# Edge-conditioned graph network layers with batch normalization and a node prediction

A Trainium2 kernel in raw Bass, and a series of changes to it. Each change is traced through the code, then its result is given.

Each layer walks G groups of 25 tiles of 128 edges. Some source rows arrive by indirect DMA, and the rest are picked by PE with the one-hot `low_hot`, which ACT builds in `compare_keys` in two halves per group. DVE multiplies the rows by edge features into `xw`, PE sums up to four blocks per round into one of the two `p_z` banks, ACT copies the round to `z`, and PE moves it into `p_zT` and `p_zxT` in `bank[2]` with a matmul against `merge`. ACT copies those to `zT` and `zxT`, PE forms the messages of up to five rounds in `p_agg`, also in `bank[2]`, and DVE adds them into `agg`. Every engine runs its own program, and only counted semaphores order them.

## The inputs

The reference program's inputs, by name, type and shape:

~~~text
x: float32 [12500, 16]
src: int32 [400000]
dst: int32 [400000]
edge_attr_8: float32 [400000, 8]
L0_gnn_edge_w: float32 [3, 8, 256]
L0_gnn_edge_b: float32 [3, 256]
L0_gnn_root_w: float32 [3, 16, 16]
L0_gnn_root_b: float32 [3, 16]
L0_gnn_bn_gamma: float32 [2, 16]
L0_gnn_bn_beta: float32 [2, 16]
L0_gnn_pred_w: float32 [16, 16]
L0_gnn_pred_b: float32 [16]
~~~

## The kernel

This version passes the check below. Parts that the changes do not touch are left out, as marked.

~~~python
from contextlib import ExitStack
import concourse.bass as bass
from concourse import mybir
P = 128
ALU = mybir.AluOpType
ACT = mybir.ActivationFunctionType
AX_X = mybir.AxisListType.X
F32 = mybir.dt.float32
F32R = mybir.dt.float32r
I16 = mybir.dt.int16
I32 = mybir.dt.int32
U8 = mybir.dt.uint8
TILES = 25
RUN = 5
BLOCKS = TILES // RUN
PICKS = (10, 10, 11)
MOST = max(PICKS)
FOLD = 4
FINE = 28
ROWS = 448
PASSES = 2 * FOLD - 1
BANKS = 4
SLOTS = 5
PAIR = 2
GANG = 4
SPAN = 100
SHIFTS = 4
QUAD = 4
MERGE_AT = 3
SEND_AT = 8
HALF = MOST - 5
KEYS = 3
TURNS = 3
BREATH = 7
TRIPLE = 3
WIN = 32
FAR_WIN = 112
NODE_P = 125
ROOM = 4
SUB = 4
EPS = 1e-5
CREDIT = SLOTS
def gnn_kernel(nc, x, src, dst, edge_attr, edge_w, edge_b, root_w, root_b, gamma, beta, pred_w, pred_b, out):
    N, D = x.shape
    E, F = edge_attr.shape
    L = edge_w.shape[0]
    FD = F * D
    GE = P * TILES
    G = E // GE
    BODIES = G // SLOTS
    PER = N // NODE_P
    CHUNKS = PER // SUB
    CN = NODE_P * SUB
    NB = G * BLOCKS
    R = -(-NB // GANG)
    QROUNDS = QUAD * BLOCKS // GANG
    FAR = -(-N // FAR_WIN)
    assert E == G * GE and G == BODIES * SLOTS and FD == P and D * (F + 1) <= 512
    assert GANG * WIN == P and QROUNDS * SPAN <= 512 and NB == BLOCKS * G
    assert N == NODE_P * PER and PER == CHUNKS * SUB and CHUNKS % SLOTS == 0 and CN <= 512
    SELW = FINE * D
    HALF_P = P // 2
    PLACES = FINE * ROWS
    assert SELW <= 512 and PLACES >= N and 2 * ROWS == PASSES * P
    table = nc.dram_tensor("node_table", [PLACES, D], F32, kind="Internal").ap()
    keys = nc.dram_tensor("edge_keys", [G, MOST * P], I16, kind="Internal").ap()
    def picks(g):
        return PICKS[g % len(PICKS)]
    def fetches(g):
        return TILES - picks(g)
    def first_pick(g):
        return MOST - picks(g)
    def parts(g):
        return slice(first_pick(g), HALF), slice(HALF, MOST)
    def total(of, k):
        return k // G * sum(map(of, range(G))) + sum(map(of, range(k % G)))
    def picks_before(k):
        return total(picks, k)
    def blocks_of(a, tail=""):
        return a.rearrange(f"(n p j) {tail} -> n p j {tail}", p=P, j=RUN)
    src_b, dst_b, ea_b = blocks_of(src), blocks_of(dst), blocks_of(edge_attr, "f")
    with ExitStack() as ctx:
        def sb(name, shape, dt=F32):
            return ctx.enter_context(nc.sbuf_tensor(name, shape, dt))
        def ps(name, shape):
            return ctx.enter_context(nc.psum_tensor(name, shape, F32))
        def sem(name):
            return ctx.enter_context(nc.semaphore(name))
        idx = [sb(f"idx{u}", [P, TILES - min(PICKS)], I32) for u in range(SLOTS)]
        ea = [sb(f"ea{u}", [P, TILES, F]) for u in range(SLOTS)]
        WIDTH = D + FD
# ... lines 92 to 96 left out
        x_far = xbig[:, 0:RUN * WIDTH].rearrange("p (a b) -> p a b", b=WIDTH)
        hot = [sb("hot0", [P, TILES, WIN])]
        hot += [rows_room[:, i * TILES * WIN:(i + 1) * TILES * WIN].rearrange("p (t w) -> p t w", w=WIN)
                for i in range(TRIPLE - 1)]
        h_room = sb("h_room", [P, ROOM * SUB * NODE_P])
# ... lines 102 to 113 left out
        NODES = FOLD * SELW
# ... lines 115 to 122 left out
        KEYED = MOST * P
        USED = max(PER * D, NODES)
# ... lines 125 to 129 left out
        SOURCES = (BLOCKS - BLOCKS // 2) * RUN * P
        assert N + WIN < 1 << 15 and src_at + SOURCES + KEYED <= TRIPLE * TILES * WIDTH
        src_rows = xbig[0:G, src_at:src_at + SOURCES].bitcast(I32)
        by_tile = src_rows.rearrange("g (a p j) -> g a j p", a=SOURCES // (RUN * P), j=RUN)
# ... lines 134 to 162 left out
        eps = sb("eps", [P, 1])
        z = [sb(f"z{i}", [P, D + FD]) for i in range(PAIR)]
        zT = sb("zT", [P, QROUNDS, SPAN])
        zxT = sb("zxT", [D, QROUNDS, SPAN])
        low_c = sb("low_c", [G, BLOCKS])
        ones = sb("ones", [P, P])
# ... lines 169 to 176 left out
        bn_r = sb("bn_r", [D, 1])
        bn_a = sb("bn_a", [D, 1])
        bn_t = sb("bn_t", [D, 1])
        bn_b = sb("bn_b", [D, 1])
        bn_diag = sb("bn_diag", [D, 2 * D])
        far_idx, far_ea, far_rel = (
            distance[i][:].rearrange("p a b -> p (a b)").bitcast(dt)[:, 0:n]
            for i, dt, n in ((0, I32, RUN), (1, F32, RUN * F), (2, F32, RUN)))
        far_ea = far_ea.rearrange("p (j f) -> p j f", f=F)
        far_hot = spread[:].rearrange("p a b c -> p (a b c)")[:, 0:RUN * FAR_WIN].rearrange("p (j w) -> p j w", w=FAR_WIN)
        far_z = z[0][0:FAR_WIN, :]
        far_zT = zT[:].rearrange("p q w -> p (q w)")[:, 0:FAR_WIN]
        far_zxT = zxT[:].rearrange("p q w -> p (q w)")[:, 0:FAR_WIN]
        far_col = sb("far_col", [P, 1])
        far_col_i = sb("far_col_i", [P, 1], I32)
        bank = [ps(f"bank{i}", [P, 512]) for i in range(8)]
        QUADS = -(-G // QUAD)
        p_z = [bank[i][:, 0:D + FD] for i in range(PAIR)]
        p_zT = [bank[2][:, i * 2 * SPAN:i * 2 * SPAN + SPAN] for i in range(PAIR)]
        p_zxT = [bank[2][0:D, i * 2 * SPAN + SPAN:(i + 1) * 2 * SPAN] for i in range(PAIR)]
        assert PAIR * 2 * SPAN <= 512
        p_agg = [bank[2][q % GANG * WIN:q % GANG * WIN + D, q // GANG * SPAN:(q // GANG + 1) * SPAN]
                 for q in range(QROUNDS)]
        p_far, p_far_agg = bank[0][0:FAR_WIN, 0:D + FD], bank[1][0:D, 0:FAR_WIN]
        p_farT, p_farxT = bank[2][:, 0:FAR_WIN], bank[2][0:D, FAR_WIN:2 * FAR_WIN]
        p_sel = [bank[3 + i][:, 0:SELW] for i in range(BANKS)]
        p_t = [bank[i][0:NODE_P, 0:SUB * D].rearrange("p (m d) -> p m d", d=D) for i in range(TURNS)]
        WIDE = TILES * F
        assert PAIR * WIDE + FAR_WIN <= 512
        p_ea = [bank[7][:, i * WIDE:(i + 1) * WIDE].rearrange("p (j f) -> p j f", f=F) for i in range(PAIR)]
        p_col = bank[7][:, PAIR * WIDE:PAIR * WIDE + FAR_WIN]
        p_norm = bank[6][0:NODE_P, 0:2 * D]
        p_r = [bank[i][0:D, 0:CN].rearrange("d (m p) -> d m p", m=SUB) for i in range(TURNS, 2 * TURNS)]
        p_root = [bank[TURNS + i // GANG][i % GANG * WIN:i % GANG * WIN + D, 0:CN].rearrange("d (m p) -> d m p", m=SUB)
                  for i in range(2 * GANG)]
        s_const = sem("const_loaded")
        s_dst = sem("dst_loaded")
        s_iota = sem("iota_done")
        s_v = sem("vector_step")
        s_base = sem("base_step")
# ... lines 217 to 250 left out
        s_low = sem("low_onehot_ready")
        s_pick = sem("tile_picked")
        s_taken = sem("pick_taken")
        s_mask = sem("masks_ready")
# ... lines 255 to 261 left out
        s_merge = sem("merge_onehot_ready")
        s_z = sem("round_copied")
        s_T = sem("sums_transposed")
        s_zT = sem("transposed_copied")
        s_mm = sem("messages_ready")
        s_add = sem("messages_added")
        s_x = sem("x_loaded")
        s_out = sem("output_written")
# ... lines 270 to 283 left out
        def chunk_of(c):
            return agg[:, 0:N].rearrange("d (p m) -> d m p", m=PER)[:, bass.ds(c * SUB, SUB), :]
        def run_of(c):
            return agg[:, c * CN:(c + 1) * CN].rearrange("d (m p) -> d m p", m=SUB)
        def bodies(eng):
            for b in range(BODIES):
                yield b, b == 0, b == BODIES - 1
        def node_chunks(eng, n0):
            for c in range(CHUNKS):
                yield c, c % SLOTS, n0 + c
        def rounds_done(g):
            return R if g == G - 1 else BLOCKS * (g + 1) // GANG
        def rounds_of(g):
            return range(rounds_done(g - 1) if g else 0, rounds_done(g))
        def stepped(k):
            return k // G * R + rounds_done(k % G)
        def summed(k):
            return k // G * R + -(-(k % G + 1) * BLOCKS // GANG)
        def quad_rounds(q):
            return range(q * QROUNDS, min((q + 1) * QROUNDS, R))
        def landed(eng, layer, g):
            done = sum(fetches(i) for i in range(g % SLOTS, g + 1, SLOTS))
            every = sum(fetches(i) for i in range(g % SLOTS, G, SLOTS))
            eng.wait_ge(s_gath[g % SLOTS], (layer * every + done) * 16)
        def ends_quad(g):
            return g % QUAD == QUAD - 1 or g == G - 1
        def apart(eng):
            eng.sem_inc(s_mark, 1)
        def farthest(eng):
            eng.wait_ge(s_flag, 1)
            return eng.value_load(far_i[0:1, 0:1], min_val=0, max_val=N + WIN)
        @block.sync
        def _(sp):
# ... lines 317 to 325 left out
            def write_table(layer):
                sp.wait_ge(s_rows, layer + 1)
                sp.dma_start(table[0:N, :].rearrange("(p m) d -> p m d", m=PER), rows).then_inc(s_table, 16)
                sp.wait_ge(s_table, layer * 16 + 16)
                sp.wait_ge(s_padw, 16)
                by_row = table.rearrange("(r f) d -> r (f d)", f=FINE)
                whole = (FOLD - 1) * P
                sp.dma_start(nodes_raw[:, 0:FOLD - 1, :, :].rearrange("p k f d -> p k (f d)"),
                             by_row[0:whole, :].rearrange("(k p) x -> p k x", p=P)).then_inc(s_nload, 16)
                for i in range(2):
                    sp.dma_start(nodes_raw[i * HALF_P:(i + 1) * HALF_P, FOLD - 1, :, :].rearrange("p f d -> p (f d)"),
                                 by_row[whole:ROWS, :]).then_inc(s_nload, 16)
            def load_far(layer):
                with sp.Fori(0, NB) as n:
                    sp.wait_ge(s_fgo, layer * NB + n + 1)
                    sp.dma_start(far_idx, src_b[bass.ds(n, 1), :, :].rearrange("n p j -> (n p) j")).then_inc(s_fload, 16)
                    sp.dma_start(far_ea, ea_b[bass.ds(n, 1), :, :, :].rearrange("n p j f -> (n p) j f")
                                 ).then_inc(s_fload, 16)
            def load_edges(layer, b, u):
                sp.wait_ge(s_prod, layer * G + b * SLOTS + (u + 1))
                n = (b * SLOTS + u) * BLOCKS
                blocks = (TILES - min(PICKS)) // RUN
                sp.dma_start(idx[u][:].rearrange("p (a j) -> p a j", j=RUN),
                             src_b[n:n + blocks, :, :].rearrange("a p j -> p a j")).then_inc(s_idx[u], 16)
                sp.dma_start(ea[u][:].rearrange("p (a j) f -> p a (j f)", j=RUN),
                             ea_b[n:n + BLOCKS, :, :, :].rearrange("a p j f -> p a (j f)")).then_inc(s_idx[u], 16)
            def load_keys(layer, b, u):
                sp.wait_ge(s_keyd, 16)
                sp.wait_ge(s_low, (layer * G + b * SLOTS) * 2 + (2 * u + 2 * CREDIT - 2))
                g = b * SLOTS + u
                sp.dma_start(key[u % KEYS][:, first_pick(g):MOST, :].rearrange("p t e -> p (t e)"),
                             keys[g:g + 1, first_pick(g) * P:MOST * P].to_broadcast([P, picks(g) * P])).then_inc(s_key[u], 16)
            AHEAD = 2
            def load_others(layer):
                for u in range(AHEAD, SLOTS):
                    load_keys(layer, 0, u)
                for b in range(1, BODIES):
                    for u in range(SLOTS):
                        load_edges(layer, b, u)
                        load_keys(layer, b, u)
                far = farthest(sp)
                with sp.If(far > WIN - 1):
                    load_far(layer)
                sp.sem_inc(s_mark, 1)
# ... lines 370 to 397 left out
            def gather_far(layer):
                with pool.Fori(0, NB) as n:
                    pool.wait_ge(s_fload, (layer * NB + n) * 32 + 32)
                    apart(pool)
                    for j in range(RUN):
                        pool.indirect_dma_start(
                            out=x_far[:, j, 0:D], out_offset=None, in_=table[:, :],
                            in_offset=bass.IndirectOffsetOnAxis(ap=far_idx[:, j:j + 1], axis=0),
                        ).then_inc(s_fgath, 16)
# ... lines 407 to 430 left out
        def _(dve):
            steps = [0]
            def step(ins):
                steps[0] += 1
                ins.then_inc(s_v, 1)
                dve.wait_ge(s_v, steps[0])
# ... lines 437 to 475 left out
            def cells(of, tiles, j):
                return of[:, tiles, :].rearrange("g (a j) p -> g a j p", j=j)
# ... lines 478 to 492 left out
            for c in range(-(-MOST // GANG)):
                some = min(GANG, MOST - c * GANG)
                dve.wait_ge(s_fineT, c + 1)
                nc.vector.tensor_copy(fine[:, :, c * GANG:c * GANG + some].rearrange("p g t -> p t g"),
                                      bank[c][:, 0:some * G].rearrange("p (t g) -> p t g", g=G)).then_inc(s_fine, 1)
            dve.wait_ge(s_dst, 32)
            step(nc.vector.tensor_copy(dst_at, dst_at.bitcast(I32)))
# ... lines 500 to 532 left out
            def set_weights(layer):
                nc.vector.tensor_copy(w_now[:], w_all[:, bass.ds(layer, 1), :].rearrange("p l o -> p (l o)"))
                nc.vector.tensor_copy(eb_now[:], eb_all[:, bass.ds(layer, 1), :].rearrange("p l o -> p (l o)"))
                nc.vector.tensor_copy(rw_now[:], rw_all[:, bass.ds(layer, 1), :].rearrange("p l o -> p (l o)")
                                      ).then_inc(s_w, 1)
            def root_sums(layer):
                for c, u, n in node_chunks(dve, layer * 2 * CHUNKS):
                    dve.wait_ge(s_root, n + (1 + CREDIT))
                    nc.vector.tensor_scalar(run_of(c), p_root[c % len(p_root)], rb_all[:, bass.ds(layer, 1)], None,
                                            ALU.add).then_inc(s_node, 1)
                dve.wait_ge(s_node, (layer * 2 + 1) * CHUNKS + CREDIT)
                apart(dve)
            def segments_far(layer):
                with dve.Fori(0, NB) as n:
# ... lines 547 to 549 left out
                    nc.vector.tensor_scalar(far_rel, dst_rel[:, bass.ds(n, 1), :].rearrange("p n j -> p (n j)"),
                                            float(FAR_WIN - WIN), None, ALU.add).then_inc(s_fv, 1)
                    nc.vector.tensor_scalar(far_col[:], base_f[:, bass.ds(n, 1)], float(WIN - FAR_WIN), None,
                                            ALU.add).then_inc(s_fv, 1)
# ... lines 554 to 573 left out
            def onehots(buf, rel):
                _, tiles, wide = buf.shape
                return nc.vector.tensor_tensor(
                    buf, p_col[:, 0:wide].unsqueeze(1).to_broadcast([P, tiles, wide]),
                    rel.unsqueeze(2).to_broadcast([P, tiles, wide]), ALU.is_equal)
            def products(buf, rows_of, features):
                tiles = buf.shape[1]
                xj = rows_of.unsqueeze(2).to_broadcast([P, tiles, F, D])
                ef = features.unsqueeze(3).to_broadcast([P, tiles, F, D])
                return nc.vector.tensor_tensor(
                    buf[:, :, D:D + FD].rearrange("p j (f d) -> p j f d", d=D), xj, ef, ALU.mult)
# ... lines 585 to 598 left out
            def compare_targets(layer, b, u):
                k = layer * G + b * SLOTS + u
                if k >= TRIPLE:
                    dve.wait_ge(s_round, summed(k - TRIPLE))
                n = (b * SLOTS + u) * BLOCKS
                onehots(hot[(b * SLOTS + u) % TRIPLE][:], dst_rel[:, n:n + BLOCKS, :].rearrange("p n j -> p (n j)")).then_inc(s_hot, 1)
            def set_masks(layer, b, u):
                k = layer * G + b * SLOTS + u
                g = b * SLOTS + u
                here = slice(first_pick(g), MOST)
                n = picks(g)
                if k > 1:
                    dve.wait_ge(s_taken, picks_before(k - 1))
                nc.vector.tensor_tensor(
                    mask[k % PAIR][:, here, :], p_col[:, 0:FINE].unsqueeze(1).to_broadcast([P, n, FINE]),
                    fine[:, g, here].unsqueeze(2).to_broadcast([P, n, FINE]),
                    ALU.is_equal).then_inc(s_mask, 1)
            def take_picks(layer, b, u, half):
                k = layer * G + b * SLOTS + u
                part = parts(k % G)[half]
                t0, t1 = part.start, part.stop
                before = picks_before(k)
                dve.wait_ge(s_mask, k + 1)
                dve.wait_ge(s_xg, k * 2 + half)
                for t in range(t0, t1):
                    n = before + t - first_pick(k % G)
                    dve.wait_ge(s_pick, n + 1)
                    nc.vector.tensor_tensor(
                        spread[:, t - t0, :, :],
# ... lines 628 to 632 left out
            def multiply_picked(layer, b, u):
                k = layer * G + b * SLOTS + u
                dve.wait_ge(s_ea, k + 1)
                dve.wait_ge(s_xg, k * 2 + 2)
                if k >= TRIPLE:
                    dve.wait_ge(s_round, summed(k - TRIPLE))
                taken = slice(fetches(k % G), TILES)
                products(xw[k % TRIPLE][:, taken, :], xg[u][:, taken, :], p_ea[k % PAIR][:, taken, :])
            def multiply_fetched(layer, b, u):
                k = layer * G + b * SLOTS + u
                landed(dve, layer, b * SLOTS + u)
                here = slice(0, fetches(k % G))
                products(xw[k % TRIPLE][:, here, :], xg[u][:, here, :],
                         p_ea[k % PAIR][:, here, :]).then_inc(s_prod, 1)
            def set_merges(layer, g):
                for r in rounds_of(g):
                    n = layer * R + r
                    if n >= SHIFTS:
                        dve.wait_ge(s_T, n - SHIFTS + 1)
                    nc.vector.tensor_scalar(merge[r % SHIFTS][:], p_col[:, 0:SPAN], slide[:, r:r + 1], None,
                                            ALU.is_equal).then_inc(s_merge, 1)
            def read_bases(rounds):
                return [dve.value_load(base_i[0:1, r:r + 1], min_val=0, max_val=N - 1) for r in rounds]
            def add_quad(layer, q, bases):
                rounds = quad_rounds(q)
                dve.wait_ge(s_mm, layer * QUADS + q + 1)
                for r, base in zip(rounds, bases):
                    here = agg[:, bass.ds(base, SPAN)]
                    dve.wait_ge(s_add, layer * R + r + CREDIT)
                    nc.vector.tensor_tensor(here, here, p_agg[r % QROUNDS], ALU.add).then_inc(s_add, 1)
            def copy_features(layer, b, u):
                body = layer * BODIES + b + u // SLOTS
                k = layer * G + b * SLOTS + u
                u = u % SLOTS
                dve.wait_ge(s_idx[u], body * 32 + 32)
                dve.wait_ge(s_prod, k + CREDIT - 1)
                nc.vector.tensor_copy(p_ea[k % PAIR], ea[u][:]).then_inc(s_ea, 1)
            def segments(layer):
                copy_features(layer, 0, 0)
# ... lines 672 to 695 left out
                add_quad(layer, QUADS - 1, read_bases(quad_rounds(QUADS - 1)))
                dve.wait_ge(s_add, layer * R + (R + CREDIT))
                apart(dve)
                far = farthest(dve)
# ... lines 700 to 708 left out
            BN_STEPS = 6
            for layer in range(L - 1):
                segments(layer)
                taken = [0]
                def link(ins):
                    taken[0] += 1
                    ins.then_inc(s_v, 1)
                    dve.wait_ge(s_v, layer * BN_STEPS + (steps[0] + taken[0]))
# ... lines 717 to 733 left out
                dve.wait_ge(s_norm, layer + 1)
                dve.wait_ge(s_node, (layer * 2 + 2) * CHUNKS + CREDIT)
                apart(dve)
                scale, shift = (p_norm[:, i * D:(i + 1) * D].unsqueeze(1).to_broadcast([NODE_P, PER, D])
                                for i in range(2))
                link(nc.vector.tensor_tensor(rows, rows, scale, ALU.mult))
                link(nc.vector.tensor_tensor(rows, rows, shift, ALU.add))
                assert taken[0] == BN_STEPS
                nc.vector.tensor_scalar(rows, rows, 0.0, None, ALU.max).then_inc(s_rows, 1)
                compare_targets(layer + 1, 0, 0)
# ... lines 744 to 748 left out
            for c, u, n in node_chunks(dve, (2 * L - 1) * CHUNKS):
                dve.wait_ge(s_root, n + (1 + CREDIT))
                nc.vector.tensor_tensor(rows[:, bass.ds(c * SUB, SUB), :], p_t[u % TURNS],
                                        x_nm[:, bass.ds(c * SUB, SUB), :], ALU.add).then_inc(s_node, 1)
            dve.wait_ge(s_node, 2 * L * CHUNKS + CREDIT)
            nc.vector.tensor_tensor(rows, rows, pb[:].unsqueeze(1).to_broadcast([NODE_P, PER, D]),
                                    ALU.add).then_inc(s_rows, 1)
        @block.scalar
        def _(act):
# ... lines 758 to 763 left out
            for cb in range(CHUNKS // SLOTS):
# ... lines 765 to 767 left out
                for u in range(SLOTS):
                    c = cb * SLOTS + u
                    nc.scalar.activation(stage[u], rows[:, bass.ds(c * SUB, SUB), :], ACT.Copy).then_inc(s_stage, 1)
                for u in range(SLOTS):
                    c = cb * SLOTS + u
                    act.wait_ge(s_chT, cb * SLOTS + (u + 1))
                    nc.scalar.activation(chunk_of(c), p_r[u % TURNS], ACT.Copy).then_inc(s_first, 1)
            act.wait_ge(s_first, CHUNKS)
            def normed(number, function=ACT.Relu, chunk=run_of, **norm):
                for c, u, n in node_chunks(act, number * CHUNKS):
                    act.wait_ge(s_root, n + 1)
                    nc.scalar.activation(hT[u][:], chunk(c), function, **norm).then_inc(s_hT, 1)
            normed(0)
            def copy_rounds(layer, g):
                for r in rounds_of(g):
                    n = layer * R + r
                    act.wait_ge(s_round, n + 1)
                    if n >= PAIR:
                        act.wait_ge(s_T, n - PAIR + 1)
                    nc.scalar.activation(z[r % PAIR][:], p_z[r % PAIR], ACT.Copy).then_inc(s_z, 1)
            def copy_transposed(layer, rounds):
                if rounds:
                    act.wait_ge(s_T, layer * R + rounds[-1] + 1)
                for r in rounds:
                    n = layer * R + r
                    if r % QROUNDS == 0 and n:
                        act.wait_ge(s_mm, layer * QUADS + r // QROUNDS)
                    nc.scalar.activation(zT[:, r % QROUNDS, :], p_zT[n % PAIR], ACT.Copy)
                    nc.scalar.activation(zxT[:, r % QROUNDS, :], p_zxT[n % PAIR], ACT.Copy).then_inc(s_zT, 1)
            def copy_segments_far(layer):
                with act.Fori(0, NB) as n:
                    with act.Fori(0, FAR) as w:
                        m = (layer * NB + n) * FAR + w
                        act.wait_ge(s_fseg, m + 1)
                        nc.scalar.activation(far_z, p_far, ACT.Copy).then_inc(s_fz, 1)
                        act.wait_ge(s_fT, m + 1)
                        nc.scalar.activation(far_zT, p_farT, ACT.Copy)
                        nc.scalar.activation(far_zxT, p_farxT, ACT.Copy).then_inc(s_fzT, 1)
            def compare_keys(layer, b, u, half, between=None):
                body = layer * BODIES + b + u // SLOTS
                k = layer * G + b * SLOTS + u
                u = u % SLOTS
                tiles = parts(k % G)[half]
                act.wait_ge(s_key[u], body * 16 + 16)
                before = k * (4 * FOLD) + half * 2 * FOLD
                act.wait_ge(s_dist, before + 1)
                for f in range(FOLD):
                    nc.scalar.activation(distance[f][:, 0:tiles.stop - tiles.start, :], key[u % KEYS][:, tiles, :], ACT.Abs,
                                         bias=low_id[:, f:f + 1]).then_inc(s_dist, 1)
                if between is not None:
                    between()
                if k:
                    act.wait_ge(s_pick, picks_before(k - 1) + parts((k - 1) % G)[half].stop - first_pick((k - 1) % G))
                for f in range(FOLD):
                    act.wait_ge(s_dist, before + f + 2)
                    nc.scalar.activation(low_hot[:, f, tiles, :], distance[f][:, 0:tiles.stop - tiles.start, :], ACT.Relu,
                                                bias=one[:], scale=-1.0).then_inc(s_dist, 1)
                act.wait_ge(s_dist, before + 2 * FOLD + 1)
                act.sem_inc(s_low, 1)
            def copy_picked_rows(layer, b, u):
                k = layer * G + b * SLOTS + u
                act.wait_ge(s_xg, k * 2 + 2)
                if k >= TRIPLE:
                    act.wait_ge(s_round, summed(k - TRIPLE))
                taken = slice(fetches(k % G), TILES)
                nc.scalar.activation(xw[k % TRIPLE][:, taken, 0:D], xg[u][:, taken, :], ACT.Copy).then_inc(s_xc, 1)
            def copy_fetched_rows(layer, b, u):
                k = layer * G + b * SLOTS + u
                landed(act, layer, b * SLOTS + u)
                here = slice(0, fetches(k % G))
                nc.scalar.activation(xw[k % TRIPLE][:, here, 0:D], xg[u][:, here, :], ACT.Copy).then_inc(s_xc, 1)
            def copy_segments(layer):
                for u, half in ((0, 0), (0, 1), (1, 0), (1, 1)):
                    compare_keys(layer, 0, u, half)
                for b, first, last in bodies(act):
                    for u in range(SLOTS):
                        g = b * SLOTS + u
                        copy_picked_rows(layer, b, u)
                        copy_fetched_rows(layer, b, u)
                        ended = rounds_of(g - 1) if g else range(0)
                        if not (last and u >= SLOTS - 2):
                            compare_keys(layer, b, u + 2, 0, lambda: copy_transposed(layer, ended))
                            compare_keys(layer, b, u + 2, 1, lambda: copy_rounds(layer, g))
                        else:
                            copy_transposed(layer, ended)
                            copy_rounds(layer, g)
                copy_transposed(layer, rounds_of(G - 1))
                far = farthest(act)
                with act.If(far > WIN - 1):
                    copy_segments_far(layer)
                act.sem_inc(s_mark, 1)
            for layer in range(L - 1):
                copy_segments(layer)
                for c, u, n in node_chunks(act, (layer * 2 + 1) * CHUNKS):
                    act.wait_ge(s_root, n + (1 + CREDIT))
                    nc.scalar.activation(rows[:, bass.ds(c * SUB, SUB), :], p_t[u % TURNS], ACT.Copy).then_inc(s_node, 1)
                act.wait_ge(s_var, layer + 2)
                nc.scalar.activation(bn_d[:], bn_m[:, 1:2], ACT.Sqrt, bias=eps[0:D, :]).then_inc(s_std, 1)
                act.wait_ge(s_bn, layer + 1)
                normed(layer * 2 + 2, bias=bn_b[:], scale=bn_a[:])
            copy_segments(L - 1)
            act.wait_ge(s_bn, L)
            normed(2 * L - 1, chunk=chunk_of)
        @block.tensor
        def _(pe):
            for _ in range(CREDIT):
                pe.sem_inc(s_root, 1)
            pe.wait_ge(s_ident, 1)
            pe.wait_ge(s_finef, 1)
            for c in range(-(-MOST // GANG)):
                for t in range(c * GANG, min(c * GANG + GANG, MOST)):
                    last = nc.tensor.transpose(bank[c][:, t % GANG * G:(t % GANG + 1) * G], fine_f[:, t, :], ident[0:G, 0:G])
                last.then_inc(s_fineT, 1)
            def find_bases():
                pe.wait_ge(s_fine, -(-MOST // GANG))
                pe.wait_ge(s_base, 1)
                for c in range(BLOCKS):
                    to = bank[0][0:G, c * P:(c + 1) * P] if c < GANG else bank[2][0:G, 0:P]
                    last = nc.tensor.transpose(to, low_p[:, c * G:(c + 1) * G], ident[:])
                last.then_inc(s_baseT, 1)
                pe.wait_ge(s_base, 2)
                nc.tensor.matmul(bank[1][:, 0:GANG * G], ones[0:G, :], low_d[:, 0:GANG * G], start=True, stop=True)
                nc.tensor.matmul(bank[2][:, P:P + G], ones[0:G, :], low_d[:, GANG * G:NB], start=True,
                                 stop=True).then_inc(s_baseT, 1)
                pe.wait_ge(s_base, 3)
                nc.tensor.transpose(bank[0][0:1, 0:P], far_p[:], ident[:]).then_inc(s_baseT, 1)
            for cb in range(CHUNKS // SLOTS):
                if cb == CHUNKS // SLOTS - 2:
                    find_bases()
                for u in range(SLOTS):
# ... lines 898 to 900 left out
                    for m in range(SUB):
                        last = nc.tensor.transpose(p_r[u % TURNS][:, m, :], stage[u][:, m, :],
                                                   ident[0:NODE_P, 0:NODE_P])
                    last.then_inc(s_chT, 1)
            pe.wait_ge(s_first, CHUNKS)
            def root_products(layer):
                pe.wait_ge(s_w, layer + 1)
                apart(pe)
                for c, u, n in node_chunks(pe, layer * 2 * CHUNKS):
                    pe.wait_ge(s_hT, layer * CHUNKS + c + 1)
                    pe.wait_ge(s_node, max(n - len(p_root) + 1, n - c) + CREDIT)
                    nc.tensor.matmul(p_root[c % len(p_root)], rw_now[:], hT[u][:], start=True, stop=True).then_inc(s_root, 1)
            root_products(0)
            def sum_round(layer, r):
                n = layer * R + r
                if n >= PAIR:
                    pe.wait_ge(s_z, n - PAIR + 1)
                blocks = range(r * GANG, min((r + 1) * GANG, NB))
                for j in range(RUN):
                    for at in blocks:
                        g, t, c = at // BLOCKS, at % BLOCKS * RUN + j, at % GANG
                        done = nc.tensor.matmul(p_z[r % PAIR][c * WIN:(c + 1) * WIN, :], hot[g % TRIPLE][:, t, :],
                                                xw[(layer * G + g) % TRIPLE][:, t, :], start=j == 0, stop=j == RUN - 1)
                done.then_inc(s_round, 1)
            def segment_sums_far(layer):
                with pe.Fori(0, NB) as n:
                    pe.wait_ge(s_fprod, layer * NB + n + 1)
                    apart(pe)
                    with pe.Fori(0, FAR) as w:
                        m = (layer * NB + n) * FAR + w
                        pe.wait_ge(s_fhot, m + 1)
                        for j in range(RUN):
                            last = nc.tensor.matmul(p_far, far_hot[:, j, :], x_far[:, j, :], start=j == 0,
                                                    stop=j == RUN - 1)
                        last.then_inc(s_fseg, 1)
                        pe.wait_ge(s_fz, m + 1)
                        nc.tensor.transpose(p_farT, far_z[:, D:D + FD], ident[0:FAR_WIN, 0:FAR_WIN])
                        nc.tensor.transpose(p_farxT, far_z[:, 0:D], ident[0:FAR_WIN, 0:FAR_WIN]).then_inc(s_fT, 1)
                        pe.wait_ge(s_fzT, m + 1)
                        nc.tensor.matmul(p_far_agg, w_now[:], far_zT, start=True, stop=False)
                        nc.tensor.matmul(p_far_agg, eb_now[:], far_zxT, start=False, stop=True).then_inc(s_fmm, 1)
            def pick(layer, b, u, t):
                k = layer * G + b * SLOTS + u
                for half, tiles in enumerate(parts(k % G)):
                    if t == tiles.start:
                        pe.wait_ge(s_low, k * 2 + (half + 1 + 2 * CREDIT))
                place_in_all = picks_before(k) + t - first_pick(k % G)
                if place_in_all >= BANKS:
                    pe.wait_ge(s_taken, place_in_all - BANKS + 1)
                for i in range(PASSES):
                    last = nc.tensor.matmul(
                        p_sel[place_in_all % BANKS], low_hot[:, i // 2, t, :],
                        nodes[:, i, :, :].rearrange("p d f -> p (d f)"), start=i == 0, stop=i == PASSES - 1)
                last.then_inc(s_pick, 1)
            def transpose_round(layer, r):
                n = layer * R + r
                pe.wait_ge(s_merge, n + 1)
                nc.tensor.matmul(p_zT[n % PAIR], z[r % PAIR][:, D:D + FD], merge[r % SHIFTS][:], start=True, stop=True)
                nc.tensor.matmul(p_zxT[n % PAIR], z[r % PAIR][:, 0:D], merge[r % SHIFTS][:], start=True, stop=True).then_inc(s_T, 1)
            def transpose_rounds(layer, rounds):
                if rounds:
                    n, after = layer * R + rounds[0], layer * R + rounds[-1] + 1
                    pe.wait_ge(s_z, after)
                    if n:
                        pe.wait_ge(s_zT, n)
                    pe.wait_ge(s_add, layer * R + rounds[-1] - rounds[-1] % QROUNDS + CREDIT)
                for r in rounds:
                    transpose_round(layer, r)
            def messages_of(layer, q):
                rounds = quad_rounds(q)
                count = len(rounds)
                pe.wait_ge(s_zT, layer * R + rounds[-1] + 1)
                for first in range(0, count, GANG):
                    some = range(first, min(first + GANG, count))
                    for q in some:
                        nc.tensor.matmul(p_agg[q], w_now[:], zT[:, q, :], start=True, stop=False)
                    for q in some:
                        last = nc.tensor.matmul(p_agg[q], eb_now[:], zxT[:, q, :], start=False, stop=True)
                last.then_inc(s_mm, 1)
            def segment_sums(layer):
                pe.wait_ge(s_nodes, layer + 1)
                apart(pe)
                pe.wait_ge(s_node, (layer * 2 + 1) * CHUNKS + CREDIT)
                apart(pe)
                for t in range(first_pick(0), MOST):
                    pick(layer, 0, 0, t)
                for b, first, last in bodies(pe):
                    for u in range(SLOTS):
                        g = b * SLOTS + u
                        k = layer * G + g
                        ended = rounds_of(g - 1) if g else range(0)
                        for t in range(MOST):
                            if not (last and u == SLOTS - 1) and t >= first_pick(g + 1):
                                pick(layer, b, u + 1, t)
                            if t == MERGE_AT:
                                transpose_rounds(layer, ended)
                            if t == SEND_AT and ended and ends_quad(g - 1):
                                messages_of(layer, (g - 1) // QUAD)
                        pe.wait_ge(s_hot, k + 1)
                        pe.wait_ge(s_xc, 2 * k + 2)
                        pe.wait_ge(s_prod, k + (1 + CREDIT))
                        for r in rounds_of(g):
                            sum_round(layer, r)
                transpose_rounds(layer, rounds_of(G - 1))
                messages_of(layer, QUADS - 1)
                far = farthest(pe)
                with pe.If(far > WIN - 1):
                    segment_sums_far(layer)
                pe.sem_inc(s_mark, 1)
            for layer in range(L - 1):
                segment_sums(layer)
                pe.wait_ge(s_sum, layer + 1)
                for c, u, n in node_chunks(pe, (layer * 2 + 1) * CHUNKS):
                    pe.wait_ge(s_node, n + (CREDIT - 1))
                    apart(pe)
                    for m in range(SUB):
                        last = nc.tensor.transpose(p_t[u % TURNS][:, m, :], chunk_of(c)[:, m, :], ident[0:D, 0:D])
                    last.then_inc(s_root, 1)
                pe.wait_ge(s_diag, layer + 1)
                apart(pe)
                nc.tensor.matmul(p_norm, ones[0:D, 0:NODE_P], bn_diag[:], start=True, stop=True).then_inc(s_norm, 1)
                root_products(layer + 1)
            segment_sums(L - 1)
            for c, u, n in node_chunks(pe, (2 * L - 1) * CHUNKS):
                pe.wait_ge(s_hT, L * CHUNKS + c + 1)
                pe.wait_ge(s_node, n + (CREDIT - 1))
                apart(pe)
                for m in range(SUB):
                    last = nc.tensor.matmul(p_t[u % TURNS][:, m, :], hT[u][:, m, :], pw[:], start=True, stop=True)
                last.then_inc(s_root, 1)
def kernel(**inputs):
# ... lines 1032 to 1044 left out
    for name, a in laid.items():
        a = _np.ascontiguousarray(a)
        arrays[f"in_{name}"] = a
        args.append(nc.dram_tensor(f"in_{name}", a.shape, _mybir.dt.from_np(a.dtype), kind="ExternalInput").ap())
    o = nc.dram_tensor("out_x", w["x"].shape, _mybir.dt.float32, kind="ExternalOutput").ap()
# ... lines 1050 to 1053 left out
~~~

## The check

Each version is built for the chip and then run in the instruction-level simulator with its race detector on. The run must end, and the outputs must be finite and agree with the reference within bounds. A version can fail by a data race (a PSUM bank conflict among them), a semaphore race, a deadlock, NaN or inf, wrong values, a read of memory that it has not written, or a refusal by the build. The simulator fills memory that was never written with NaN and refuses most reads of bytes that still belong to an earlier tile.

## Change 1, to the kernel above

This one passes the check and is taken as given; a later change starts from it.

~~~diff
--- before.py
+++ after.py
@@ -988,7 +988,7 @@
                     for u in range(SLOTS):
                         g = b * SLOTS + u
                         k = layer * G + g
-                        ended = rounds_of(g - 1) if g else range(0)
+                        ended = list(rounds_of(g - 1)) if g else []
                         for t in range(MOST):
                             if not (last and u == SLOTS - 1) and t >= first_pick(g + 1):
                                 pick(layer, b, u + 1, t)
~~~

## Change 2, on top of change 1

~~~diff
--- before.py
+++ after.py
@@ -194,8 +194,9 @@
         p_z = [bank[i][:, 0:D + FD] for i in range(PAIR)]
         p_zT = [bank[2][:, i * 2 * SPAN:i * 2 * SPAN + SPAN] for i in range(PAIR)]
         p_zxT = [bank[2][0:D, i * 2 * SPAN + SPAN:(i + 1) * 2 * SPAN] for i in range(PAIR)]
-        assert PAIR * 2 * SPAN <= 512
-        p_agg = [bank[2][q % GANG * WIN:q % GANG * WIN + D, q // GANG * SPAN:(q // GANG + 1) * SPAN]
+        SIDE = D + FD
+        assert SIDE + 2 * SPAN <= 512 and PAIR * 2 * SPAN <= 512 and QROUNDS <= 2 * GANG
+        p_agg = [bank[0][q % GANG * WIN:q % GANG * WIN + D, SIDE + q // GANG * SPAN:SIDE + (q // GANG + 1) * SPAN]
                  for q in range(QROUNDS)]
         p_far, p_far_agg = bank[0][0:FAR_WIN, 0:D + FD], bank[1][0:D, 0:FAR_WIN]
         p_farT, p_farxT = bank[2][:, 0:FAR_WIN], bank[2][0:D, FAR_WIN:2 * FAR_WIN]
@@ -786,12 +787,11 @@
                         act.wait_ge(s_T, n - PAIR + 1)
                     nc.scalar.activation(z[r % PAIR][:], p_z[r % PAIR], ACT.Copy).then_inc(s_z, 1)
             def copy_transposed(layer, rounds):
-                if rounds:
-                    act.wait_ge(s_T, layer * R + rounds[-1] + 1)
                 for r in rounds:
                     n = layer * R + r
                     if r % QROUNDS == 0 and n:
                         act.wait_ge(s_mm, layer * QUADS + r // QROUNDS)
+                    act.wait_ge(s_T, n + 1)
                     nc.scalar.activation(zT[:, r % QROUNDS, :], p_zT[n % PAIR], ACT.Copy)
                     nc.scalar.activation(zxT[:, r % QROUNDS, :], p_zxT[n % PAIR], ACT.Copy).then_inc(s_zT, 1)
             def copy_segments_far(layer):
@@ -954,22 +954,17 @@
                 last.then_inc(s_pick, 1)
             def transpose_round(layer, r):
                 n = layer * R + r
+                pe.wait_ge(s_z, n + 1)
                 pe.wait_ge(s_merge, n + 1)
+                if n >= PAIR:
+                    pe.wait_ge(s_zT, n - PAIR + 1)
                 nc.tensor.matmul(p_zT[n % PAIR], z[r % PAIR][:, D:D + FD], merge[r % SHIFTS][:], start=True, stop=True)
                 nc.tensor.matmul(p_zxT[n % PAIR], z[r % PAIR][:, 0:D], merge[r % SHIFTS][:], start=True, stop=True).then_inc(s_T, 1)
-            def transpose_rounds(layer, rounds):
-                if rounds:
-                    n, after = layer * R + rounds[0], layer * R + rounds[-1] + 1
-                    pe.wait_ge(s_z, after)
-                    if n:
-                        pe.wait_ge(s_zT, n)
-                    pe.wait_ge(s_add, layer * R + rounds[-1] - rounds[-1] % QROUNDS + CREDIT)
-                for r in rounds:
-                    transpose_round(layer, r)
             def messages_of(layer, q):
                 rounds = quad_rounds(q)
                 count = len(rounds)
                 pe.wait_ge(s_zT, layer * R + rounds[-1] + 1)
+                pe.wait_ge(s_add, layer * R + rounds[0] + CREDIT)
                 for first in range(0, count, GANG):
                     some = range(first, min(first + GANG, count))
                     for q in some:
@@ -993,7 +988,8 @@
                             if not (last and u == SLOTS - 1) and t >= first_pick(g + 1):
                                 pick(layer, b, u + 1, t)
                             if t == MERGE_AT:
-                                transpose_rounds(layer, ended)
+                                for r in ended:
+                                    transpose_round(layer, r)
                             if t == SEND_AT and ended and ends_quad(g - 1):
                                 messages_of(layer, (g - 1) // QUAD)
                         pe.wait_ge(s_hot, k + 1)
@@ -1001,7 +997,8 @@
                         pe.wait_ge(s_prod, k + (1 + CREDIT))
                         for r in rounds_of(g):
                             sum_round(layer, r)
-                transpose_rounds(layer, rounds_of(G - 1))
+                for r in rounds_of(G - 1):
+                    transpose_round(layer, r)
                 messages_of(layer, QUADS - 1)
                 far = farthest(pe)
                 with pe.If(far > WIN - 1):
~~~

The change moves `p_agg` into `bank[0]` beside `p_z[0]`, and transposes and copies rounds with per-round waits, the `s_add` wait now in `messages_of`. Two things are to be checked: whether `add_quad`'s reads of `p_agg` stay apart from other engines' accesses to `bank[0]`, and whether `transpose_round`'s writes into `bank[2]` stay apart from `copy_transposed`'s reads of the other `p_zT` slot.

`messages_of` first writes the moved `p_agg` at `SEND_AT` in iteration g = 4, and only after `s_zT` has counted rounds 0 to 4. DVE's first read waits `s_mm` after that. Every access to `p_agg` in `bank[0]` thus follows ACT's copies of rounds 3 and 4, so `bank[2]` is tested first.

`BLOCKS * (g + 1) // GANG` gives 1, 2, 3, 5, so `rounds_of(3)` is the first group with two rounds, 3 and 4. A single round n is safe: its `s_z` count comes from `copy_rounds`, which ACT issues after `copy_transposed` of the previous round. Rounds 3 and 4 get both `s_z` counts from one `copy_rounds(layer, 3)`, before either is copied out of `bank[2]`.

In layer 0, round 4 waits `s_zT` at 4 - `PAIR` + 1 = 3, which is round 2's copy. PE goes on to write `p_zT[0]` while `act.wait_ge(s_T, n + 1)`, at 4, releases ACT to read `p_zT[1]`. Both slots lie in `bank[2]` on all partitions, and the Trainium skill's PSUM page says that different addresses still collide there.

Verdict: it fails with a data race.

Result: the version failed with a data race.

~~~text
PsumBankConflict: PSUM bank conflict (core 0): Activation READ(bank2) and the earlier PE WRITE(bank2) both use PSUM bank 2, partitions 0-31, and nothing orders them: the earlier instruction is PE instruction #638 and engine Activation is only synchronized with PE instructions through #637. Two engines may not access one 2048-byte PSUM bank within the same 32-partition quadrant at the same time, reads included and whether or not their bytes overlap (here partitions 0-127 on PE and 0-127 on Activation): the bank is one single-ported RAM per partition and the hardware does not arbitrate. On trn2 the NEFF runs to completion and NRT reports TRAINIUM_NC_ERROR_TYPE_PSUM_COLLISION (NRT_EXEC_COMPLETED_WITH_ERR, code 1004), a colliding read can return corrupted data and a colliding Activation or DVE write is mostly dropped; measured for every pairing of a PE write, an Activation read or write and a DVE read or write in one block, clean across quadrants and across banks. Order the two with a semaphore wait, or put them on different banks. (neuron-cc's scheduler fences such pairs, in a pass concourse does not run; Tile serializes the accesses to each PSUM bank.)
[cut]
~~~

## Change 3, to the kernel above

~~~diff
--- before.py
+++ after.py
@@ -809,6 +809,8 @@
                 u = u % SLOTS
                 tiles = parts(k % G)[half]
                 act.wait_ge(s_key[u], body * 16 + 16)
+                if k:
+                    act.wait_ge(s_pick, picks_before(k - 1) + parts((k - 1) % G)[half].stop - first_pick((k - 1) % G))
                 before = k * (4 * FOLD) + half * 2 * FOLD
                 act.wait_ge(s_dist, before + 1)
                 for f in range(FOLD):
~~~

The change adds to `compare_keys` a copy of its `s_pick` wait before the distances are computed, and keeps the later one. Two things are to be checked: whether PE can pass `transpose_rounds` and reach the first half's last pick before ACT runs `copy_transposed`, and whether `messages_of` at `SEND_AT` has the `s_zT` count it needs while ACT waits for the second half's picks.

With `HALF` = 6, the first call of `compare_keys` in ACT's group g now waits for group g + 1 through tile 5 before `copy_transposed` runs. PE makes those picks in iteration g and calls `transpose_rounds` at tile 3. From ACT, that call needs `s_z` for `rounds_of(g - 1)` and `s_zT` through `rounds_of(g - 2)`. ACT raised both in its group g - 1, in the two calls for group g + 1. The copies now held back are read by PE only from tile 8 on, after tile 5 in PE's program, so no circle forms.

At `SEND_AT` = 8, `messages_of` waits `s_zT` for the quad's last round, which belongs to `rounds_of(g - 1)`. ACT copies that round in the first call, which is released by tile 5 and finds `s_T` already raised from tile 3. The second call waits for tile 10 only afterwards. Its `copy_rounds(layer, g)` already waited `s_round`, which PE raises after tile 10. The kept later wait still precedes every `low_hot` write.

Verdict: it passes the check.

Result: the version passed the check.

## Change 4, to the kernel above

~~~diff
--- before.py
+++ after.py
@@ -993,7 +993,8 @@
                             if not (last and u == SLOTS - 1) and t >= first_pick(g + 1):
                                 pick(layer, b, u + 1, t)
                             if t == MERGE_AT:
-                                transpose_rounds(layer, ended)
+                                for r in ended:
+                                    transpose_round(layer, r)
                             if t == SEND_AT and ended and ends_quad(g - 1):
                                 messages_of(layer, (g - 1) // QUAD)
                         pe.wait_ge(s_hot, k + 1)
@@ -1001,7 +1002,8 @@
                         pe.wait_ge(s_prod, k + (1 + CREDIT))
                         for r in rounds_of(g):
                             sum_round(layer, r)
-                transpose_rounds(layer, rounds_of(G - 1))
+                for r in rounds_of(G - 1):
+                    transpose_round(layer, r)
                 messages_of(layer, QUADS - 1)
                 far = farthest(pe)
                 with pe.If(far > WIN - 1):
~~~

The change replaces both calls of `transpose_rounds` by loops that call `transpose_round` directly. Two things are to be checked: whether the remaining waits ensure that `copy_rounds` has written `z[r % PAIR]` before PE reads it, and whether they ensure that `copy_transposed` and `add_quad` have finished reading `bank[2]` before `p_zT` and `p_zxT` are written again.

`copy_rounds` on ACT writes `z[r % PAIR]` and raises `s_z`. `transpose_round` on PE reads that buffer and itself waits only `s_merge`, which DVE raises for the one-hot in `merge`. The `s_z` wait sits in `transpose_rounds`, now never called, and the one in `sum_round` starts at n = 2.

Take round 0 of layer 0, transposed in iteration g = 1 at tile 3. PE's last wait on ACT is in `pick`, `s_low` for group 2's first half, at 4 + 1 + 2 * `CREDIT`. ACT raises that at the end of `compare_keys` with half 0. `copy_rounds(layer, 0)` is the `between` of the next call, half 1, behind that increment. PE can read `z[0]` before ACT has written it.

The `bank[2]` guards are lost too. In iteration G - 1 no `pick` runs, so PE waits on nothing that ACT raises after its copies of `rounds_of(G - 3)` before writing `p_zT` again. Round 0 comes first, so the race on `z[0]` is met first.

Verdict: it fails with a data race.

Result: the version failed with a data race.

~~~text
RaceCondition: Single-core race (core 0)
READ(z0) without proper synchronization with prior op WRITE(z0) which is Activation instruction #126, but this READ is only synchronized with Activation instructions through #121.
Prior Instruction I-45300 : ACT Activation wait:S[round_summed]>=1 out=[dt.float32@z0_set:[[144, 128], [1, 144]]] in=[dt.float32@bank0_set:[[512, 128], [1, 144]], 0, 1, 0] func=ActivationFunctionType.Copy  update:S[round_copied]++1
Current Instruction I-63496 :  PE Matmult wait:S[merge_onehot_ready]>=1 out=[dt.float32@bank2_set:[[512, 128], [1, 100]]] in=[dt.float32@merge0_set:[[100, 128], [1, 100]], dt.float32@z0_set+16:[[144, 128], [1, 128]]] start_tensor_calc=True stop_tensor_calc=True tile_size=(128, 128) tile_position=(0, 0) 
~~~
